# A change to a kernel

A Trainium2 kernel in raw Bass. Each change is traced through the code before it is run; then its result is given, and at the end why.

## The inputs

From the reference program:

~~~python
kernel_name = 'mk_seq_postln_d1_jaxref_r8_fb465f'
_drawn_inputs = setup_inputs
def setup_inputs(seed: int=0):
    np.random.seed(seed)
    _w = jnp.asarray
    def _L0_attn_setup():
        import jax, jax.numpy as jnp
        import numpy as np
        HEADS = 16
        DIM_HEAD = 64
        HEIGHT = 16
        KERNEL = 5
        DILATION = 1
        ALPHA = 32 ** 2
        def stable_softmax(t, axis=-1, alpha=ALPHA):
            t = t / alpha
            t = t - jax.lax.stop_gradient(jnp.max(t, axis=axis, keepdims=True))
            return jax.nn.softmax(t * alpha, axis=axis)
        key = jax.random.key(seed)
        ks = jax.random.split(key, 5)
        b, n, dim = (4, 4097, 128)
        inner = HEADS * DIM_HEAD
        x = jax.random.normal(ks[0], (b, n, dim), dtype=jnp.float32)
        w_qkv = jax.random.normal(ks[1], (dim, 3 * inner), dtype=jnp.float32) * dim ** (-0.5)
        w_out = jax.random.normal(ks[2], (inner, dim), dtype=jnp.float32) * inner ** (-0.5)
        b_out = jax.random.normal(ks[3], (dim,), dtype=jnp.float32) * 0.02
        w_th = jax.random.normal(ks[4], (HEADS, HEADS), dtype=jnp.float32) * HEADS ** (-0.5)
        return {'x': x, 'w_qkv': w_qkv, 'w_out': w_out, 'b_out': b_out, 'w_th': w_th}
    _L0_attn_in = _L0_attn_setup()
    def _L0_ffn_setup():
        import jax, jax.numpy as jnp
        import numpy as np
        EPS = 1e-08
        def _ternary_linear(x, w):
            alpha = jnp.mean(jnp.abs(w))
            w_t = jnp.sign(w) * (jnp.abs(w) > 0.5 * alpha).astype(w.dtype)
            w_q = w + jax.lax.stop_gradient(w_t - w)
            d = x.shape[-1]
            rms = jnp.sqrt(jnp.sum(x * x, axis=-1, keepdims=True)) / jnp.sqrt(jnp.asarray(d, x.dtype))
            x_norm = x / (rms + EPS)
            return jnp.einsum('bsd,fd->bsf', x_norm, w_q)
        key = jax.random.key(seed)
        k1, k2, k3 = jax.random.split(key, 3)
        d_model, d_ff = (128, 512)
        B, S = (4, 512)
        x = jax.random.normal(k1, (B, S, d_model), dtype=jnp.float32)
        w_up = jax.random.normal(k2, (d_ff, d_model), dtype=jnp.float32) * 0.02
        w_down = jax.random.normal(k3, (d_model, d_ff), dtype=jnp.float32) * 0.02
        return {'x': x, 'w_up': w_up, 'w_down': w_down}
    _L0_ffn_in = _L0_ffn_setup()
    _d = {'L0_attn_x': _L0_attn_in['x'], 'L0_attn_w_qkv': _L0_attn_in['w_qkv'], 'L0_attn_w_out': _L0_attn_in['w_out'], 'L0_attn_b_out': _L0_attn_in['b_out'], 'L0_attn_w_th': _L0_attn_in['w_th'], 'L0_ffn_w_up': _L0_ffn_in['w_up'], 'L0_ffn_w_down': _L0_ffn_in['w_down']}
    _x0 = _d['L0_attn_x']
    _d['L0_attn_x'] = jax.random.normal(jax.random.fold_in(jax.random.key(seed), 1), (2, 1024, 128), dtype=_x0.dtype)
    del _x0
    return _d
def setup_inputs(seed=0):
    import zlib
    import numpy as np
    out = dict(_drawn_inputs(seed))
    spreads = {}
    factors = {'L0_attn_b_out': 2.782}
    for name, (base, spread) in spreads.items():
        noise = np.random.default_rng([zlib.crc32(name.encode()), seed]).standard_normal(out[name].shape)
        drawn = base * np.exp(spread * noise) if base else spread * noise
        out[name] = jnp.asarray(drawn.astype(out[name].dtype))
    for name, factor in factors.items():
        out[name] = (out[name] * factor).astype(out[name].dtype)
    return out
~~~

## The kernel

This version passes the check below. Parts that the changes do not touch are left out, as marked.

~~~python
import concourse.bass as bass
from concourse import mybir
from contextlib import ExitStack
F32 = mybir.dt.float32
F32R = mybir.dt.float32r
BF16 = mybir.dt.bfloat16
ALU = mybir.AluOpType
ACT = mybir.ActivationFunctionType
AX = mybir.AxisListType
RADD = bass.bass_isa.ReduceOp.add
B, N, D = 2, 1024, 128
H, DH = 16, 64
INNER = H * DH
FF = 512
P = 128
BLK = 16
SEG = BLK + 1
WIN = 3 * SEG - 1
PITCH = 64
IL = 8
ITER_TOK = 512
ITERS = B * N // ITER_TOK
IBLK = ITER_TOK // BLK
CHUNK = 256
CBLK = CHUNK // BLK
CPAIR = CBLK // 2
STEP_BLK = 4
SLOTS = IBLK // STEP_BLK
TILES = 2 * STEP_BLK
NEG = -float(2.0 ** 100)
XCOLS = (IBLK + 2) * SEG
LEAD = 2 * BLK
XROWS = LEAD + ITER_TOK
SCALE = float(DH) ** -0.5
EPS_LN, EPS_RMS = 1e-5, 1e-8
TPI = ITER_TOK // P
NT = B * N // P
FT = FF // P
CONSTS = (-0.5, 0.5, -1.0, EPS_LN, EPS_RMS, 1.0 / FF)
MINUS_HALF, HALF, MINUS_ONE, C_EPS_LN, C_EPS_RMS, C_PER_FF = range(6)
def attention_ffn(nc, x, w_qkv, w_out, b_out, w_th, w_up, w_down, out, x_rows, bos_rows, pt_rows):
    ctx = ExitStack()
    with ctx:
        def sb(name, shape, dt=F32):
            return ctx.enter_context(nc.sbuf_tensor(name, shape, dt))
        def sem(name):
            return ctx.enter_context(nc.semaphore(name))
# ... lines 48 to 50 left out
        sel8 = sb("sel8", [P, IL])
        wth8 = sb("wth8", [P, H])
        kron = sb("kron", [P, P])
        zrow = sb("zrow", [LEAD, 2 * P])
        tsum = sb("tsum", [P, 8])
        v0T = sb("v0T", [P, 8 * B])
        consts = sb("consts", [P, len(CONSTS), TPI])
# ... lines 58 to 65 left out
        xq = sb("xq", [P, NT, P])
        with ExitStack() as queries:
            xTh = queries.enter_context(nc.sbuf_tensor("xTh", [P, B * N], F32R))
        attnT = sb("attnT", [P, B * N])
        xTl = sb("xTl", [P, B * N], F32R)
        xT17 = sb("xT17", [P, ITERS, IBLK + 2, SEG])
        xw = [sb(f"xw{i}", [P, CPAIR, 2, P], F32R) for i in range(2)]
        with ExitStack() as prep:
            def pb(name, shape, dt=F32):
                return prep.enter_context(nc.sbuf_tensor(name, shape, dt))
            wT = pb("wT", [P, 24, P])
            PT = pb("PT", [P, H, P])
# ... lines 78 to 80 left out
            R = pb("R", [P, H, P])
            w_ff = pb("w_ff", [P, 2, FF])
            tern = pb("tern", [P, 2, FF])
            xs = pb("xs", [P, NT, 2, P])
        with ExitStack() as attention:
            def ab(name, shape, dt=F32):
                return attention.enter_context(nc.sbuf_tensor(name, shape, dt))
# ... lines 88 to 91 left out
            AT = [ab(f"AT{i}", [P, 2, 512], F32R) for i in range(2)]
            Yb = [ab(f"Yb{i}", [P, CHUNK // IL, P]) for i in range(2)]
            E = [ab(f"E{i}", [P, TILES, PITCH]) for i in range(2)]
# ... lines 95 to 120 left out
        bank = [ctx.enter_context(nc.psum_tensor(f"bank{i}", [P, 512], F32)) for i in range(8)]
        S_BANK, Y_BANK, T_BANK, C_BANK, O_BANK = [0, 1], [2, 3], 4, [5, 6], 7
        s_xq = [sem(f"s_xq{i}") for i in range(2 * B)]
        s_wqkv = [sem(f"s_wqkv{c}") for c in range(3)]
        s_wout, s_small, s_wff = map(sem, ("s_wout", "s_small", "s_wff"))
        s_ident, s_pool, s_const, s_sel8, s_kron, s_zero = map(sem, (
            "s_ident", "s_pool", "s_const", "s_sel8", "s_kron", "s_zero"))
        s_fill, s_eva, s_evd = map(sem, ("s_fill", "s_evac_act", "s_evac_dve"))
        s_wop, s_xsh, s_xsl, s_pt, s_R = map(sem, ("s_wop", "s_xsh", "s_xsl", "s_pt", "s_R"))
        s_xrows = [sem(f"s_xrows{b}") for b in range(B)]
        s_asum, s_atot, s_thr, s_ternd, s_tern = map(sem, ("s_asum", "s_atot", "s_thr", "s_ternd", "s_tern"))
        s_mask, s_sel = sem("s_mask"), sem("s_sel")
        MASKS = 1 + 2 * 4 + 2
        s_win = [sem("s_win0"), sem("s_win1")]
        s_Y, s_Ye = sem("s_Y"), sem("s_Ye")
        s_S, s_max, s_sub, s_exp, s_sum, s_rec, s_norm = map(sem, (
            "s_S", "s_max", "s_sub", "s_exp", "s_sum", "s_rec", "s_norm"))
        s_T, s_ATh, s_ATl = map(sem, ("s_T", "s_ATh", "s_ATl"))
        s_C, s_CTh, s_CTl = map(sem, ("s_C", "s_CTh", "s_CTl"))
# ... lines 140 to 149 left out
        FILLS = ([("x", 0, 0, "AD")]
                 + [("w", i, (2, 3, 4, 5)[i], "ADAD"[i]) for i in range(4)]
                 + [("g", i, (6, 7, 0, 1)[i], "AD") for i in range(4)])
        BETWEEN = [[("x", 1, 4, "AD"), ("w", 4, 5, "A")],
                   [("w", 5, 6, "D"), ("p", 0, 4, "A"), ("p", 1, 5, "D")],
                   [("p", 2, 6, "A"), ("p", 3, 7, "D")],
                   [("x", 2, 4, "AD"), ("x", 3, 5, "AD")]]
        TAIL = ([("v0", 0, T_BANK, "D"), ("bos", 0, O_BANK, "D"), ("t", 0, 5, "A"), ("t", 1, 6, "D")]
                + [("m", i, O_BANK, "AD") for i in range(4)])
        LAG = 2
        IN_STEP = [TAIL[0:2], TAIL[2:4]] + [TAIL[4 + i:5 + i] for i in range(4)]
        ALLF = FILLS + sum(BETWEEN, []) + TAIL
        def fill_no(kind, i):
            return next(n for n, f in enumerate(ALLF) if f[:2] == (kind, i)) + 1
        def read_no(who, kind, i):
            return sum(who in f[3] for f in ALLF[:fill_no(kind, i)])
        def bank_free(eng, kind, i):
            n = fill_no(kind, i) - 1
            for before in reversed(ALLF[:n]):
                if before[2] == ALLF[n][2]:
                    if "A" in before[3]:
                        eng.wait_ge(s_eva, read_no("A", *before[:2]))
                    if "D" in before[3]:
                        eng.wait_ge(s_evd, read_no("D", *before[:2]))
                    return
        WDMAS = 2 * (3 + 1)
        XROW_DMAS = 1 + 2 * 2 + 1
        AHEAD_SUB = AHEAD_O = AHEAD_OE = 2
        AHEAD_S = AHEAD_HINV = AHEAD_DNE = 1
        AHEAD_C, AHEAD_CT, AHEAD_ATL = 9, 2 * (LAG + 1), LAG + 1
        AHEAD_T = AHEAD_ATH = AHEAD_NORM = LAG
        AHEAD_GELU = AHEAD_HT = AHEAD_HTL = AHEAD_SQ = AHEAD_BACK = 2
        AHEAD_OUT = AHEAD_Y2 = TPI + 1
        AHEAD_HRMS = 3
        STORES = 3
        AHEAD_STORE = 16 * STORES
        def since(I, j, d):
            return j >= d or I > 0
# ... lines 188 to 200 left out
        def f32(ap):
            return ap.bitcast(F32)
        block = ctx.enter_context(nc.Block())
        @block.sync
        def _(sp):
            def x_load(b):
                t0 = b * (NT // B)
                sp.dma_start(xq[:, t0:t0 + TPI, :], x[b, 1:1 + ITER_TOK, :].rearrange("(m p) c -> p m c", p=P)).then_inc(s_xq[2 * b], 16)
                if b == 0:
                    sp.dma_start(w_sb[1][:, :], w_qkv[:, INNER:2 * INNER]).then_inc(s_wqkv[1], 16)
                sp.dma_start(xq[:, t0 + TPI:t0 + 7, :], x[b, 1 + ITER_TOK:897, :].rearrange("(m p) c -> p m c", p=P)).then_inc(s_xq[2 * b + 1], 16)
                sp.dma_start(xq[0:127, t0 + 7, :], x[b, 897:1024, :]).then_inc(s_xq[2 * b + 1], 16)
            x_load(0)
            sp.dma_start(wo_sb[:, :, :], w_out.rearrange("(t p) n -> p t n", p=P)).then_inc(s_wout, 16)
            x_load(1)
            for k in range(IL):
                sp.dma_start(wth8[k:P:IL, :], w_th).then_inc(s_small, 16)
            sp.dma_start(b_sb[:, :], b_out.rearrange("(c o) -> c o", o=1)).then_inc(s_small, 16)
            for i in range(2):
                sp.dma_start(w_ff[:, i, :].rearrange("p (t d) -> p t d", t=FT) if i == 0 else w_ff[:, 1, :],
                             w_up.rearrange("(t p) d -> p t d", p=P) if i == 0 else w_down).then_inc(s_wff, 16)
            def rows_out(b):
                sp.dma_start(x_rows[2 * b, 0:LEAD, :], zrow[:, :]).then_inc(s_xrows[b], 16)
                for it in (2 * b, 2 * b + 1):
                    sp.dma_start(x_rows[it, LEAD:XROWS, :].rearrange("(m p) c -> p m c", p=P),
                                 xs[:, TPI * it:TPI * it + TPI, :, :].rearrange("p m s c -> p m (s c)")).then_inc(s_xrows[b], 16)
                    last = (b + 1) * (NT // B) - 1
                    sp.dma_start(bos_rows[it:it + 1, :], xs[127:128, last, :, :].rearrange("p s c -> p (s c)")).then_inc(s_xrows[b], 16)
                it = 2 * b + 1
                sp.dma_start(x_rows[it, 0:LEAD, :],
                             xs[P - LEAD:P, TPI * it - 1, :, :].rearrange("p s c -> p (s c)")).then_inc(s_xrows[b], 16)
            def window(I, par):
                for q in range(2):
                    for a in range(3):
                        m0, s0 = divmod(par * CHUNK + BLK * (q + a), 2 * BLK)
                        rows = x_rows.rearrange("i (m s) c -> i m s c", s=2 * BLK)
                        src = rows[I, m0:m0 + CPAIR, s0:s0 + BLK, :].rearrange("m r c -> r m c")
                        row = 64 * q + SEG * a
                        sp.dma_start(f32(xw[par][row:row + BLK, :, :, :]).rearrange("p m s c -> p m (s c)"),
                                     src).then_inc(s_win[par], 16)
                    row = 64 * q + BLK
                    sp.dma_start(f32(xw[par][row:row + SEG + 1:SEG, :, :, :]).rearrange("p m s c -> p m (s c)"),
                                 bos_rows[I, :].unsqueeze(0).unsqueeze(1).broadcast_to([2, CPAIR, 2 * P])).then_inc(s_win[par], 16)
            sp.wait_ge(s_zero, 1)
            sp.wait_ge(s_xsh, 1)
            sp.wait_ge(s_xsl, 1)
            rows_out(0)
            sp.wait_ge(s_eva, read_no("A", "p", 3))
            sp.wait_ge(s_evd, read_no("D", "p", 3))
            sp.dma_start(pt_rows.rearrange("g o c -> o g c"), PT[:, :, :]).then_inc(s_pt, 16)
            sp.wait_ge(s_xrows[0], 16 * XROW_DMAS)
            window(0, 0)
            window(0, 1)
            sp.wait_ge(s_pt, 16)
            sp.dma_start(R[:, :, :], pt_rows.rearrange("g (a b) c -> (g a) b c", a=IL)).then_inc(s_R, 16)
            sp.wait_ge(s_xsh, 2)
            sp.wait_ge(s_xsl, 2)
            rows_out(1)
            sp.wait_ge(s_xrows[1], 16 * XROW_DMAS)
            for I in range(1, ITERS):
                for par in range(2):
                    sp.wait_ge(s_C, AHEAD_C + 16 * I - 8 + 8 * par)
                    window(I, par)
            flat = out.rearrange("b n c -> (b n) c")
            sp.sem_inc(f_store, AHEAD_STORE)
            for b in range(B):
# ... lines 267 to 277 left out
        def _(pool):
            nc.gpsimd.memset(ident[:, :], 0.0).then_inc(s_pool, 1)
            pool.wait_ge(s_pool, 1)
            nc.gpsimd.affine_select(out=ident[:, :], in_=ident[:, :], compare_op=ALU.not_equal, fill=1.0,
                                    base=0, pattern=[[-1, P]], channel_multiplier=1).then_inc(s_ident, 1)
            nc.gpsimd.memset(zrow[:, :], 0.0).then_inc(s_zero, 1)
            nc.gpsimd.memset(xT17[:, 0:3:2, 0:2, 0:BLK], 0.0).then_inc(s_zero, 1)
            nc.gpsimd.memset(sel[:, :], 0.0).then_inc(s_const, 1)
            m = mask[:, :, :].rearrange("p v (r f q w) -> p v r f q w", r=2, f=2, q=2)
            nc.gpsimd.memset(mask[:, :, :], 0.0).then_inc(s_mask, 1)
            pool.wait_ge(s_mask, 1)
            n = 1
            for v in range(2):
# ... lines 291 to 297 left out
            for f in range(2):
                nc.gpsimd.memset(m[0:IL, 0, 0, f, :, 0:BLK], NEG)
                nc.gpsimd.memset(m[0:IL, 0, 0, f, 0, SEG:SEG + BLK], NEG).then_inc(s_mask, 1)
            for i in range(2):
                nc.gpsimd.memset(E[i][:, :, :], 0.0)
            for c, value in enumerate(CONSTS):
                nc.gpsimd.memset(consts[:, c, :], value)
            def x_low(b):
                t = slice(b * (NT // B), (b + 1) * (NT // B))
                pool.wait_ge(s_xsh, b + 1)
                nc.gpsimd.tensor_tensor(xs[:, t, 1, :], xq[:, t, :], xs[:, t, 0, :], ALU.subtract).then_inc(s_xsl, 1)
            pool.wait_ge(s_wout, 16)
            nc.gpsimd.tensor_copy(wo_p[:, :, :, :], wo_sb[:, :, :].rearrange("p t (b a) -> p t a b", a=IL)).then_inc(s_wop, 1)
            x_low(0)
            x_low(1)
            pool.wait_ge(s_asum, 2)
            nc.gpsimd.partition_all_reduce(tsum[:, 2:4], tsum[:, 0:2], P, RADD).then_inc(s_atot, 1)
            pool.sem_inc(s_norm, AHEAD_NORM)
            for I in range(ITERS):
                for j in range(SLOTS):
                    e = E[j % 2][:, :, 0:WIN]
                    pool.wait_ge(s_rec, SLOTS * I + j + 1)
                    nc.gpsimd.tensor_tensor(e, e, rc[j % 2][:, :].unsqueeze(2).broadcast_to([P, TILES, WIN]),
                                            ALU.mult).then_inc(s_norm, 1)
            tt = nc.gpsimd.tensor_tensor
            pool.sem_inc(f_hrms, AHEAD_HRMS)
            pool.sem_inc(f_hinv, AHEAD_HINV)
            def scale(g):
                pool.wait_ge(f_var, 4 * g + 4)
                tt(tiny[:, 0, :], mv[:, :, 1], consts[:, C_EPS_LN, :], ALU.add).then_inc(f_eps, 1)
                pool.wait_ge(f_eps, g + 1)
                tt(rstd[:, :], tiny[:, 0, :], consts[:, MINUS_HALF, :], ALU.pow).then_inc(f_rstd, 1)
            def up_scale(g):
# ... lines 331 to 364 left out
        def _(act):
            copy = lambda o, i, **k: nc.scalar.activation(o, i, ACT.Copy, **k)
            act.dma_start(w_sb[0][:, :], w_qkv[:, 0:INNER]).then_inc(s_wqkv[0], 16)
            for b in range(B):
                act.dma_start(xq[127:128, (b + 1) * (NT // B) - 1, :], x[b, 0:1, :]).then_inc(s_xq[2 * b + 1], 16)
            act.dma_start(w_sb[2][:, :], w_qkv[:, 2 * INNER:3 * INNER]).then_inc(s_wqkv[2], 16)
            def fills(fs):
                for kind, i, bk, who in fs:
                    if "A" not in who:
                        continue
                    act.wait_ge(s_fill, fill_no(kind, i))
                    if kind == "x":
                        copy(xTh[:, 512 * i:512 * (i + 1)], bank[bk][:, :]).then_inc(s_eva, 1)
                        if i % 2 == 1:
                            t = slice(i // 2 * (NT // B), (i // 2 + 1) * (NT // B))
                            copy(xs[:, t, 0, :].bitcast(F32R), xq[:, t, :]).then_inc(s_xsh, 1)
                    elif kind == "w":
                        copy(wT[:, 4 * i:4 * i + 4, :], bank[bk][:, :].rearrange("p (t c) -> p t c", t=4)).then_inc(s_eva, 1)
                    elif kind == "g":
                        hs = heads(i)
                        copy(Gh[:, hs[0]:hs[-1] + 1:2, :], bank[bk][:, :].rearrange("p (t c) -> p t c", t=4),
                             scale=SCALE).then_inc(s_eva, 1)
                    elif kind == "p":
                        hs = heads(i)
                        copy(PT[:, hs[0]:hs[-1] + 1:2, :], bank[bk][:, :].rearrange("p (t c) -> p t c", t=4)).then_inc(s_eva, 1)
                    elif kind == "m":
                        o = Mh[:, :, 32 * i:32 * i + 32].rearrange("p h (a b) -> p a h b", b=IL)
                        copy(o, bank[bk][:, :].rearrange("p (a h b) -> p a h b", a=4, b=IL)).then_inc(s_eva, 1)
                    elif kind == "t":
                        copy(wuT[:, :], bank[bk][:, :]).then_inc(s_eva, 1)
# ... lines 395 to 411 left out
            for I in range(ITERS):
                for j in range(SLOTS):
                    if j == 1 + LAG:
                        act.wait_ge(s_O, AHEAD_O + 2 * I - 1)
                    if j == 5 + LAG:
                        act.wait_ge(s_O, AHEAD_O + 2 * I)
                    if I == 0 and j == LAG:
                        for b in range(B):
                            act.wait_ge(s_xrows[b], 16 * XROW_DMAS)
                        act.wait_ge(s_pt, 16)
                    if since(I, j, LAG + 1):
                        ct_hi(j, 16 * I + 2 * (j - LAG - 1))
# ... lines 424 to 504 left out
        def _(dve):
# ... lines 506 to 508 left out
            def fills(fs):
                for kind, i, bk, who in fs:
                    if "D" not in who:
                        continue
                    dve.wait_ge(s_fill, fill_no(kind, i))
                    if kind == "x":
                        dve.wait_ge(s_eva, read_no("A", kind, i))
                        v.tensor_copy(xT17[:, i, 2:IBLK + 2, 0:BLK], bank[bk][:, :].rearrange("p (u s) -> p u s", s=BLK))
                        if i % 2 == 0:
                            v.tensor_copy(xT17[:, i + 1, 0:2, 0:BLK],
                                          bank[bk][:, 512 - LEAD:512].rearrange("p (u s) -> p u s", s=BLK))
                        else:
                            v.tensor_copy(xT17[:, i - 1:i + 1, :, BLK],
                                          bank[bk][:, 511:512].unsqueeze(2).broadcast_to([P, 2, IBLK + 2]))
                        o = slice(512 * i, 512 * (i + 1))
                        v.tensor_tensor(xTl[:, o], bank[bk][:, :], f32(xTh[:, o]), ALU.subtract).then_inc(s_evd, 1)
                    elif kind == "w":
                        v.tensor_copy(wT[:, 4 * i:4 * i + 4, :], bank[bk][:, :].rearrange("p (t c) -> p t c", t=4)).then_inc(s_evd, 1)
                    elif kind == "g":
                        hs = heads(i)
                        o = slice(hs[0], hs[-1] + 1, 2)
                        dve.wait_ge(s_eva, read_no("A", kind, i))
                        v.scalar_tensor_tensor(out=Gl[:, o, :], in0=bank[bk][:, :].rearrange("p (t c) -> p t c", t=4),
                                               scalar=SCALE, in1=f32(Gh[:, o, :]), op0=ALU.mult,
                                               op1=ALU.subtract).then_inc(s_evd, 1)
                    elif kind == "p":
                        hs = heads(i)
                        v.tensor_copy(PT[:, hs[0]:hs[-1] + 1:2, :], bank[bk][:, :].rearrange("p (t c) -> p t c", t=4)).then_inc(s_evd, 1)
                    elif kind == "m":
                        o = slice(32 * i, 32 * i + 32)
                        dve.wait_ge(s_eva, read_no("A", kind, i))
                        v.tensor_tensor(Ml[:, :, o].rearrange("p h (a b) -> p a h b", b=IL),
                                        bank[bk][:, :].rearrange("p (a h b) -> p a h b", a=4, b=IL),
                                        f32(Mh[:, :, o]).rearrange("p h (a b) -> p a h b", b=IL),
                                        ALU.subtract).then_inc(s_evd, 1)
                    elif kind == "t":
                        v.tensor_copy(wdT[:, :, :], bank[bk][:, :].rearrange("p (t c) -> p t c", t=4)).then_inc(s_evd, 1)
                    elif kind == "v0":
                        v.tensor_copy(v0T[:, :], bank[bk][:, 0:16]).then_inc(s_evd, 1)
                    elif kind == "bos":
                        v.tensor_copy(bosT[:, :], bank[bk][:, 0:B]).then_inc(s_evd, 1)
            fills(FILLS)
            dve.wait_ge(s_const, 1)
            v.tensor_copy(sel[0:IL, :].rearrange("p (h k) -> p h k", k=IL),
                          ident[0:IL, 0:IL].unsqueeze(1).broadcast_to([IL, H, IL])).then_inc(s_sel, 1)
            for fs in BETWEEN:
                fills(fs)
            dve.wait_ge(s_small, 16 * (IL + 1))
            dve.wait_ge(s_sel8, 1)
            v.tensor_tensor(kron[:, :].rearrange("p (h k) -> p h k", k=IL),
                            wth8[:, :].unsqueeze(2).broadcast_to([P, H, IL]),
                            sel8[:, :].unsqueeze(1).broadcast_to([P, H, IL]), ALU.mult).then_inc(s_kron, 1)
            dve.wait_ge(s_wff, 32)
            for k in range(2):
                v.tensor_reduce(tsum[:, k:k + 1], w_ff[:, k, :], AX.X, ALU.add, apply_absolute_value=True).then_inc(s_asum, 1)
            def ternary():
                dve.wait_ge(s_atot, 1)
                v.tensor_scalar(tsum[:, 4:6], tsum[:, 2:4], 1.0 / (FF * D), 0.5, ALU.mult, ALU.mult).then_inc(s_thr, 1)
                v.tensor_scalar(tsum[:, 6:8], tsum[:, 2:4], 1.0 / (FF * D), -0.5, ALU.mult, ALU.mult).then_inc(s_thr, 1)
                dve.wait_ge(s_thr, 2)
                for k in range(2):
                    v.tensor_scalar(tern[:, k, :], w_ff[:, k, :], tsum[:, 6 + k:7 + k], None, ALU.is_lt).then_inc(s_ternd, 1)
                dve.wait_ge(s_ternd, 2)
                for k in range(2):
                    v.scalar_tensor_tensor(out=w_ff[:, k, :], in0=w_ff[:, k, :], scalar=tsum[:, 4 + k:5 + k],
                                           in1=tern[:, k, :], op0=ALU.is_gt, op1=ALU.subtract).then_inc(s_tern, 1)
# ... lines 575 to 709 left out
        def _(pe):
# ... lines 711 to 720 left out
            def fills(fs):
                for kind, i, bk, who in fs:
                    bank_free(pe, kind, i)
                    bnk = bank[bk]
                    if kind in "gp" and i % 2 == 0:
                        even = bnk
                        continue
                    if kind == "x":
                        if i == 0:
                            pe.wait_ge(s_ident, 1)
                        pe.wait_ge(s_xq[i], 48 if i % 2 else 16)
                        for k in range(4):
                            ins = nc.tensor.transpose(bnk[:, P * k:P * k + P], xq[:, 4 * i + k, :], ident[:, :])
                    elif kind == "w":
                        pe.wait_ge(s_wqkv[i // 2], 16)
                        for k in range(4):
                            c = P * (4 * (i % 2) + k)
                            ins = nc.tensor.transpose(bnk[:, P * k:P * k + P], w_sb[i // 2][:, c:c + P], ident[:, :])
                    elif kind == "g":
                        if i == 1:
                            pe.wait_ge(s_eva, read_no("A", "w", 2))
                            pe.wait_ge(s_evd, read_no("D", "w", 3))
                        for k in range(4):
                            h, lo, hi = heads(i - 1)[k] // 2, slice(0, DH), slice(DH, P)
                            pair = mm(even[:, P * k:P * k + P], wT[lo, h, :], wT[lo, 8 + h, :], start=True, stop=True)
                            ins = mm(bnk[:, P * k:P * k + P], wT[hi, h, :], wT[hi, 8 + h, :], start=True, stop=True)
                        pair.then_inc(s_fill, 1)
                    elif kind == "p":
                        if i == 1:
                            pe.wait_ge(s_wop, 1)
                            pe.wait_ge(s_eva, read_no("A", "w", 4))
                            pe.wait_ge(s_evd, read_no("D", "w", 5))
                        for k in range(4):
                            h, lo, hi = heads(i - 1)[k] // 2, slice(0, DH), slice(DH, P)
                            pair = mm(even[:, P * k:P * k + P], wo_p[lo, h, :, :].rearrange("p a b -> p (a b)"),
                                      wT[lo, 16 + h, :], start=True, stop=True)
                            ins = mm(bnk[:, P * k:P * k + P], wo_p[hi, h, :, :].rearrange("p a b -> p (a b)"),
                                     wT[hi, 16 + h, :], start=True, stop=True)
                        pair.then_inc(s_fill, 1)
                    elif kind == "m":
                        if i == 0:
                            pe.wait_ge(s_R, 16)
                            pe.wait_ge(s_kron, 1)
                        for k in range(4):
                            ins = mm(bnk[:, P * k:P * k + P], R[:, 4 * i + k, :], kron[:, :], start=True, stop=True)
                    elif kind == "t":
                        pe.wait_ge(s_tern, 2)
                        for k in range(4):
                            ins = nc.tensor.transpose(bnk[:, P * k:P * k + P], w_ff[:, i, P * k:P * k + P], ident[:, :])
                    elif kind == "v0":
                        for k in range(8):
                            c = P * k
                            ins = mm(bnk[:, 2 * k:2 * k + 2], w_sb[2][:, c:c + P], xT17[:, 0:3:2, 0, BLK], start=True, stop=True)
                    elif kind == "bos":
                        pe.wait_ge(s_evd, read_no("D", "v0", 0))
                        for k in range(8):
                            ins = mm(bnk[:, 0:2], wo_sb[:, k, :], v0T[:, 2 * k:2 * k + 2], start=(k == 0), stop=(k == 7))
                    ins.then_inc(s_fill, 1)
            fills(FILLS)
            for b in range(8):
                if b % 4 == 0:
                    pe.wait_ge(s_eva, read_no("A", "g", 1 + b // 2))
                    pe.wait_ge(s_evd, read_no("D", "g", 1 + b // 2))
                if b >= 2:
                    pe.wait_ge(s_Ye, b - 1)
                y_part(b % 2, slice(0, CHUNK), 2 * b)
                if b % 2 == 1:
                    fills(BETWEEN[b // 2])
            pe.wait_ge(s_evd, read_no("D", "x", 3))
            pe.wait_ge(s_zero, 2)
            pe.wait_ge(s_mask, MASKS)
            pe.wait_ge(s_sel, 1)
# ... lines 793 to 823 left out
            for I in range(ITERS):
                for j in range(SLOTS):
                    k = j % 2
                    if since(I, j, LAG):
                        pe.wait_ge(s_ATl, AHEAD_ATL + SLOTS * I + j - LAG)
                        transposes(j, SLOTS * I + j + 1 - LAG)
                    pe.wait_ge(s_sub, AHEAD_SUB + SLOTS * I + j - 1)
                    if j % 4 == 0:
                        pe.wait_ge(s_Ye, 16 * I + 2 * j + 8)
# ... lines 833 to 854 left out
                    if j < len(IN_STEP):
                        if I < 1:
                            fills(IN_STEP[j])
                    if j == LAG:
                        pe.wait_ge(s_eva, read_no("A", "t", 0))
                        pe.wait_ge(s_evd, read_no("D", "t", 1))
                    if j == 4 + LAG:
                        pe.wait_ge(s_eva, read_no("A", "m", 3))
                        pe.wait_ge(s_evd, read_no("D", "m", 3))
                    if since(I, j, 4 + LAG):
                        n, p = divmod(j + 4 - LAG, 4)
# ... lines 866 to 869 left out
                    if since(I, j, LAG):
                        pe.wait_ge(s_ATl, AHEAD_ATL + SLOTS * I + j + 1 - LAG)
                        pe.wait_ge(s_CTl, AHEAD_CT + 16 * I + 2 * (j - LAG))
                        if (j - LAG) % 4 == 0:
                            pe.wait_ge(s_win[j // 4], 16 * WDMAS * (I + 1))
                        c_part(j)
            last = SLOTS * ITERS
            for j in range(LAG):
                pe.wait_ge(s_ATl, AHEAD_ATL + last + j - LAG)
                transposes(j, last + j + 1 - LAG)
                o_part(4 - LAG + j, 0)
# ... lines 881 to 952 left out
_INS = ["L0_attn_x", "L0_attn_w_qkv", "L0_attn_w_out", "L0_attn_b_out", "L0_attn_w_th", "L0_ffn_w_up", "L0_ffn_w_down"]
def kernel(**inputs):
# ... lines 955 to 958 left out
    arrays, args = {}, []
    for name in _INS:
        a = np.ascontiguousarray(inputs[name])
        arrays[f"in_{name}"] = a
        args.append(nc.dram_tensor(f"in_{name}", a.shape, mybir.dt.from_np(a.dtype), kind="ExternalInput").ap())
    out = nc.dram_tensor("out", (B, N, D), F32, kind="ExternalOutput").ap()
    x_rows = nc.dram_tensor("x_rows", (ITERS, XROWS, 2 * D), F32, kind="Internal").ap()
    bos_rows = nc.dram_tensor("bos_rows", (ITERS, 2 * D), F32, kind="Internal").ap()
    pt_rows = nc.dram_tensor("pt_rows", (H, P, P), F32, kind="Internal").ap()
    attention_ffn(nc, *args, out, x_rows, bos_rows, pt_rows)
    r = run_bass_kernel_spmd(nc, [arrays], core_ids=[0])
    return r.results[0]["out"]
~~~

## The check

Each version is built for the chip and then run in the instruction-level simulator with its race detector on. The run must end, and the outputs must be finite and agree with the reference within bounds. A version can fail by a data race, a semaphore race, a deadlock, NaN or inf, wrong values, a read of memory that it has not written, or a refusal by the build. The simulator fills memory that was never written with NaN and refuses most reads of bytes that still belong to an earlier tile.

## Change 1, to the kernel above

~~~diff
--- before.py
+++ after.py
@@ -38,7 +38,7 @@
 FT = FF // P
 CONSTS = (-0.5, 0.5, -1.0, EPS_LN, EPS_RMS, 1.0 / FF)
 MINUS_HALF, HALF, MINUS_ONE, C_EPS_LN, C_EPS_RMS, C_PER_FF = range(6)
-def attention_ffn(nc, x, w_qkv, w_out, b_out, w_th, w_up, w_down, out, x_rows, bos_rows, pt_rows):
+def attention_ffn(nc, x, w_qkv, w_out, b_out, w_th, w_up, w_down, out, pt_rows):
     ctx = ExitStack()
     with ctx:
         def sb(name, shape, dt=F32):
@@ -51,7 +51,9 @@
         sel8 = sb("sel8", [P, IL])
         wth8 = sb("wth8", [P, H])
         kron = sb("kron", [P, P])
-        zrow = sb("zrow", [LEAD, 2 * P])
+        zrow = sb("zrow", [LEAD, P])
+        ones = sb("ones", [P, P])
+        x0T = sb("x0T", [P, B])
         tsum = sb("tsum", [P, 8])
         v0T = sb("v0T", [P, 8 * B])
         consts = sb("consts", [P, len(CONSTS), TPI])
@@ -70,6 +72,7 @@
         xTl = sb("xTl", [P, B * N], F32R)
         xT17 = sb("xT17", [P, ITERS, IBLK + 2, SEG])
         xw = [sb(f"xw{i}", [P, CPAIR, 2, P], F32R) for i in range(2)]
+        raw = sb("raw", [P, CPAIR, P])
         with ExitStack() as prep:
             def pb(name, shape, dt=F32):
                 return prep.enter_context(nc.sbuf_tensor(name, shape, dt))
@@ -81,7 +84,6 @@
             R = pb("R", [P, H, P])
             w_ff = pb("w_ff", [P, 2, FF])
             tern = pb("tern", [P, 2, FF])
-            xs = pb("xs", [P, NT, 2, P])
         with ExitStack() as attention:
             def ab(name, shape, dt=F32):
                 return attention.enter_context(nc.sbuf_tensor(name, shape, dt))
@@ -126,12 +128,11 @@
         s_ident, s_pool, s_const, s_sel8, s_kron, s_zero = map(sem, (
             "s_ident", "s_pool", "s_const", "s_sel8", "s_kron", "s_zero"))
         s_fill, s_eva, s_evd = map(sem, ("s_fill", "s_evac_act", "s_evac_dve"))
-        s_wop, s_xsh, s_xsl, s_pt, s_R = map(sem, ("s_wop", "s_xsh", "s_xsl", "s_pt", "s_R"))
-        s_xrows = [sem(f"s_xrows{b}") for b in range(B)]
-        s_asum, s_atot, s_thr, s_ternd, s_tern = map(sem, ("s_asum", "s_atot", "s_thr", "s_ternd", "s_tern"))
+        s_wop, s_x0T, s_raw0, s_pt, s_R = map(sem, ("s_wop", "s_x0T", "s_raw0", "s_pt", "s_R"))
+        s_asum, s_thr, s_ternd, s_tern = map(sem, ("s_asum", "s_thr", "s_ternd", "s_tern"))
         s_mask, s_sel = sem("s_mask"), sem("s_sel")
         MASKS = 1 + 2 * 4 + 2
-        s_win = [sem("s_win0"), sem("s_win1")]
+        s_raw, s_xwh, s_xwl, s_ones = map(sem, ("s_raw", "s_xw_high", "s_xw_low", "s_ones"))
         s_Y, s_Ye = sem("s_Y"), sem("s_Ye")
         s_S, s_max, s_sub, s_exp, s_sum, s_rec, s_norm = map(sem, (
             "s_S", "s_max", "s_sub", "s_exp", "s_sum", "s_rec", "s_norm"))
@@ -151,14 +152,18 @@
                  + [("w", i, (2, 3, 4, 5)[i], "ADAD"[i]) for i in range(4)]
                  + [("g", i, (6, 7, 0, 1)[i], "AD") for i in range(4)])
         BETWEEN = [[("x", 1, 4, "AD"), ("w", 4, 5, "A")],
-                   [("w", 5, 6, "D"), ("p", 0, 4, "A"), ("p", 1, 5, "D")],
-                   [("p", 2, 6, "A"), ("p", 3, 7, "D")],
-                   [("x", 2, 4, "AD"), ("x", 3, 5, "AD")]]
-        TAIL = ([("v0", 0, T_BANK, "D"), ("bos", 0, O_BANK, "D"), ("t", 0, 5, "A"), ("t", 1, 6, "D")]
-                + [("m", i, O_BANK, "AD") for i in range(4)])
+                   [("w", 5, 6, "D")],
+                   [("p", 0, 7, "A"), ("p", 1, 1, "D")],
+                   [("p", 2, 4, "A"), ("p", 3, 5, "D")]]
+        IN_STEP = [[("a", 0, 6, "D"), ("v0", 0, 7, "D")],
+                   [("bos", 0, 6, "D"), ("x", 2, 5, "AD"), ("x", 3, 7, "AD")],
+                   [], [], [], []]
+        T_STEP, M_STEPS = 1, (2, 3, 4, 5)
+        IN_STEP[T_STEP] += [("t", 0, 4, "A"), ("t", 1, 6, "D")]
+        for i, j in enumerate(M_STEPS):
+            IN_STEP[j].append(("m", i, 7, "AD"))
         LAG = 2
-        IN_STEP = [TAIL[0:2], TAIL[2:4]] + [TAIL[4 + i:5 + i] for i in range(4)]
-        ALLF = FILLS + sum(BETWEEN, []) + TAIL
+        ALLF = FILLS + sum(BETWEEN, []) + sum(IN_STEP, [])
         def fill_no(kind, i):
             return next(n for n, f in enumerate(ALLF) if f[:2] == (kind, i)) + 1
         def read_no(who, kind, i):
@@ -172,8 +177,17 @@
                     if "D" in before[3]:
                         eng.wait_ge(s_evd, read_no("D", *before[:2]))
                     return
-        WDMAS = 2 * (3 + 1)
-        XROW_DMAS = 1 + 2 * 2 + 1
+        def pieces(I, par):
+            n = 0
+            for q in range(2):
+                for a in range(3):
+                    d = q + a - 2
+                    s0 = 1 + (I % 2) * ITER_TOK + par * CHUNK + BLK * d
+                    n += 2 if s0 < 1 or s0 + CHUNK > N else 1
+            n += (I % 2 and par) + 2 * (I % 2 == 0 and par == 0)
+            return n
+        def landed(I, par):
+            return 16 * sum(pieces(*divmod(c, 2)) for c in range(2 * I + par + 1))
         AHEAD_SUB = AHEAD_O = AHEAD_OE = 2
         AHEAD_S = AHEAD_HINV = AHEAD_DNE = 1
         AHEAD_C, AHEAD_CT, AHEAD_ATL = 9, 2 * (LAG + 1), LAG + 1
@@ -213,54 +227,48 @@
             x_load(0)
             sp.dma_start(wo_sb[:, :, :], w_out.rearrange("(t p) n -> p t n", p=P)).then_inc(s_wout, 16)
             x_load(1)
-            for k in range(IL):
-                sp.dma_start(wth8[k:P:IL, :], w_th).then_inc(s_small, 16)
+            sp.dma_start(wth8[:, :], w_th.unsqueeze(1).broadcast_to([H, IL, H])).then_inc(s_small, 16)
             sp.dma_start(b_sb[:, :], b_out.rearrange("(c o) -> c o", o=1)).then_inc(s_small, 16)
             for i in range(2):
                 sp.dma_start(w_ff[:, i, :].rearrange("p (t d) -> p t d", t=FT) if i == 0 else w_ff[:, 1, :],
                              w_up.rearrange("(t p) d -> p t d", p=P) if i == 0 else w_down).then_inc(s_wff, 16)
-            def rows_out(b):
-                sp.dma_start(x_rows[2 * b, 0:LEAD, :], zrow[:, :]).then_inc(s_xrows[b], 16)
-                for it in (2 * b, 2 * b + 1):
-                    sp.dma_start(x_rows[it, LEAD:XROWS, :].rearrange("(m p) c -> p m c", p=P),
-                                 xs[:, TPI * it:TPI * it + TPI, :, :].rearrange("p m s c -> p m (s c)")).then_inc(s_xrows[b], 16)
-                    last = (b + 1) * (NT // B) - 1
-                    sp.dma_start(bos_rows[it:it + 1, :], xs[127:128, last, :, :].rearrange("p s c -> p (s c)")).then_inc(s_xrows[b], 16)
-                it = 2 * b + 1
-                sp.dma_start(x_rows[it, 0:LEAD, :],
-                             xs[P - LEAD:P, TPI * it - 1, :, :].rearrange("p s c -> p (s c)")).then_inc(s_xrows[b], 16)
             def window(I, par):
+                b = I // 2
                 for q in range(2):
                     for a in range(3):
-                        m0, s0 = divmod(par * CHUNK + BLK * (q + a), 2 * BLK)
-                        rows = x_rows.rearrange("i (m s) c -> i m s c", s=2 * BLK)
-                        src = rows[I, m0:m0 + CPAIR, s0:s0 + BLK, :].rearrange("m r c -> r m c")
-                        row = 64 * q + SEG * a
-                        sp.dma_start(f32(xw[par][row:row + BLK, :, :, :]).rearrange("p m s c -> p m (s c)"),
-                                     src).then_inc(s_win[par], 16)
-                    row = 64 * q + BLK
-                    sp.dma_start(f32(xw[par][row:row + SEG + 1:SEG, :, :, :]).rearrange("p m s c -> p m (s c)"),
-                                 bos_rows[I, :].unsqueeze(0).unsqueeze(1).broadcast_to([2, CPAIR, 2 * P])).then_inc(s_win[par], 16)
+                        s0 = 1 + (I % 2) * ITER_TOK + par * CHUNK + BLK * (q + a - 2)
+                        own = slice(64 * q + SEG * a, 64 * q + SEG * a + BLK)
+                        if s0 < 1:
+                            sp.dma_start(raw[own, 0, :], zrow[0:BLK, :]).then_inc(s_raw, 16)
+                            first, last = 1, CPAIR
+                        elif s0 + CHUNK > N:
+                            rest = min(BLK, N - s0 - (CPAIR - 1) * 2 * BLK)
+                            tail = s0 + (CPAIR - 1) * 2 * BLK
+                            sp.dma_start(raw[own.start:own.start + rest, CPAIR - 1, :], x[b, tail:tail + rest, :]).then_inc(s_raw, 16)
+                            if rest < BLK:
+                                sp.dma_start(raw[own.stop - 1:own.stop, CPAIR - 1, :], x[b, 0:1, :]).then_inc(s_raw, 16)
+                            first, last = 0, CPAIR - 1
+                        else:
+                            first, last = 0, CPAIR
+                        src = x[b, s0 + 2 * BLK * first:s0 + 2 * BLK * last, :].rearrange("(m s) c -> s m c", s=2 * BLK)
+                        sp.dma_start(raw[own, first:last, :], src[0:BLK]).then_inc(s_raw, 16)
+                    if I % 2 == 0 and par == 0:
+                        row = 64 * q + BLK
+                        sp.dma_start(raw[row:row + SEG + 1:SEG, :, :],
+                                     x[b, 0, :].unsqueeze(0).unsqueeze(1).broadcast_to([2, CPAIR, P])).then_inc(s_raw, 16)
             sp.wait_ge(s_zero, 1)
-            sp.wait_ge(s_xsh, 1)
-            sp.wait_ge(s_xsl, 1)
-            rows_out(0)
-            sp.wait_ge(s_eva, read_no("A", "p", 3))
+            sp.wait_ge(s_raw0, 1)
+            window(0, 0)
+            sp.wait_ge(s_eva, read_no("A", "p", 2))
             sp.wait_ge(s_evd, read_no("D", "p", 3))
             sp.dma_start(pt_rows.rearrange("g o c -> o g c"), PT[:, :, :]).then_inc(s_pt, 16)
-            sp.wait_ge(s_xrows[0], 16 * XROW_DMAS)
-            window(0, 0)
-            window(0, 1)
             sp.wait_ge(s_pt, 16)
             sp.dma_start(R[:, :, :], pt_rows.rearrange("g (a b) c -> (g a) b c", a=IL)).then_inc(s_R, 16)
-            sp.wait_ge(s_xsh, 2)
-            sp.wait_ge(s_xsl, 2)
-            rows_out(1)
-            sp.wait_ge(s_xrows[1], 16 * XROW_DMAS)
-            for I in range(1, ITERS):
+            for I in range(ITERS):
                 for par in range(2):
-                    sp.wait_ge(s_C, AHEAD_C + 16 * I - 8 + 8 * par)
-                    window(I, par)
+                    if I > 0 or par > 0:
+                        sp.wait_ge(s_xwl, 2 * I + par)
+                        window(I, par)
             flat = out.rearrange("b n c -> (b n) c")
             sp.sem_inc(f_store, AHEAD_STORE)
             for b in range(B):
@@ -281,8 +289,10 @@
             nc.gpsimd.affine_select(out=ident[:, :], in_=ident[:, :], compare_op=ALU.not_equal, fill=1.0,
                                     base=0, pattern=[[-1, P]], channel_multiplier=1).then_inc(s_ident, 1)
             nc.gpsimd.memset(zrow[:, :], 0.0).then_inc(s_zero, 1)
+            nc.gpsimd.memset(raw[:, :, :], 0.0).then_inc(s_raw0, 1)
             nc.gpsimd.memset(xT17[:, 0:3:2, 0:2, 0:BLK], 0.0).then_inc(s_zero, 1)
             nc.gpsimd.memset(sel[:, :], 0.0).then_inc(s_const, 1)
+            nc.gpsimd.memset(ones[:, :], 1.0).then_inc(s_ones, 1)
             m = mask[:, :, :].rearrange("p v (r f q w) -> p v r f q w", r=2, f=2, q=2)
             nc.gpsimd.memset(mask[:, :, :], 0.0).then_inc(s_mask, 1)
             pool.wait_ge(s_mask, 1)
@@ -302,16 +312,22 @@
                 nc.gpsimd.memset(E[i][:, :, :], 0.0)
             for c, value in enumerate(CONSTS):
                 nc.gpsimd.memset(consts[:, c, :], value)
-            def x_low(b):
-                t = slice(b * (NT // B), (b + 1) * (NT // B))
-                pool.wait_ge(s_xsh, b + 1)
-                nc.gpsimd.tensor_tensor(xs[:, t, 1, :], xq[:, t, :], xs[:, t, 0, :], ALU.subtract).then_inc(s_xsl, 1)
+            used = slice(0, 64 + WIN)
+            def rows_high(I, par):
+                n = 2 * I + par
+                pool.wait_ge(s_raw, landed(I, par))
+                if n >= 2:
+                    pool.wait_ge(s_C, AHEAD_C + 8 * (n - 1))
+                nc.gpsimd.tensor_copy(xw[par][used, :, 0, :], raw[used, :, :]).then_inc(s_xwh, 1)
+            def rows_low(I, par):
+                n = 2 * I + par
+                pool.wait_ge(s_xwh, n + 1)
+                nc.gpsimd.tensor_tensor(xw[par][used, :, 1, :], raw[used, :, :], f32(xw[par][used, :, 0, :]),
+                                        ALU.subtract).then_inc(s_xwl, 1)
             pool.wait_ge(s_wout, 16)
             nc.gpsimd.tensor_copy(wo_p[:, :, :, :], wo_sb[:, :, :].rearrange("p t (b a) -> p t a b", a=IL)).then_inc(s_wop, 1)
-            x_low(0)
-            x_low(1)
-            pool.wait_ge(s_asum, 2)
-            nc.gpsimd.partition_all_reduce(tsum[:, 2:4], tsum[:, 0:2], P, RADD).then_inc(s_atot, 1)
+            rows_high(0, 0)
+            rows_low(0, 0)
             pool.sem_inc(s_norm, AHEAD_NORM)
             for I in range(ITERS):
                 for j in range(SLOTS):
@@ -319,6 +335,11 @@
                     pool.wait_ge(s_rec, SLOTS * I + j + 1)
                     nc.gpsimd.tensor_tensor(e, e, rc[j % 2][:, :].unsqueeze(2).broadcast_to([P, TILES, WIN]),
                                             ALU.mult).then_inc(s_norm, 1)
+                    ahead = 2 * I + (j + 4) // 4
+                    if j % 4 == 3 and ahead < 2 * ITERS:
+                        rows_high(*divmod(ahead, 2))
+                    if j % 4 == 0 and ahead - 1 > 0:
+                        rows_low(*divmod(ahead - 1, 2))
             tt = nc.gpsimd.tensor_tensor
             pool.sem_inc(f_hrms, AHEAD_HRMS)
             pool.sem_inc(f_hinv, AHEAD_HINV)
@@ -368,6 +389,8 @@
             for b in range(B):
                 act.dma_start(xq[127:128, (b + 1) * (NT // B) - 1, :], x[b, 0:1, :]).then_inc(s_xq[2 * b + 1], 16)
             act.dma_start(w_sb[2][:, :], w_qkv[:, 2 * INNER:3 * INNER]).then_inc(s_wqkv[2], 16)
+            for b in range(B):
+                act.dma_start(x0T[:, b:b + 1], x[b, 0, :].unsqueeze(1)).then_inc(s_x0T, 16)
             def fills(fs):
                 for kind, i, bk, who in fs:
                     if "A" not in who:
@@ -375,9 +398,6 @@
                     act.wait_ge(s_fill, fill_no(kind, i))
                     if kind == "x":
                         copy(xTh[:, 512 * i:512 * (i + 1)], bank[bk][:, :]).then_inc(s_eva, 1)
-                        if i % 2 == 1:
-                            t = slice(i // 2 * (NT // B), (i // 2 + 1) * (NT // B))
-                            copy(xs[:, t, 0, :].bitcast(F32R), xq[:, t, :]).then_inc(s_xsh, 1)
                     elif kind == "w":
                         copy(wT[:, 4 * i:4 * i + 4, :], bank[bk][:, :].rearrange("p (t c) -> p t c", t=4)).then_inc(s_eva, 1)
                     elif kind == "g":
@@ -415,9 +435,7 @@
                         act.wait_ge(s_O, AHEAD_O + 2 * I - 1)
                     if j == 5 + LAG:
                         act.wait_ge(s_O, AHEAD_O + 2 * I)
-                    if I == 0 and j == LAG:
-                        for b in range(B):
-                            act.wait_ge(s_xrows[b], 16 * XROW_DMAS)
+                    if I == 0 and j == LAG + 1:
                         act.wait_ge(s_pt, 16)
                     if since(I, j, LAG + 1):
                         ct_hi(j, 16 * I + 2 * (j - LAG - 1))
@@ -543,6 +561,11 @@
                                         ALU.subtract).then_inc(s_evd, 1)
                     elif kind == "t":
                         v.tensor_copy(wdT[:, :, :], bank[bk][:, :].rearrange("p (t c) -> p t c", t=4)).then_inc(s_evd, 1)
+                    elif kind == "a":
+                        v.tensor_scalar(tsum[:, 4:6], bank[bk][:, 0:2], 1.0 / (FF * D), 0.5, ALU.mult, ALU.mult).then_inc(s_thr, 1)
+                        v.tensor_scalar(tsum[:, 6:8], bank[bk][:, 0:2], 1.0 / (FF * D), -0.5, ALU.mult, ALU.mult).then_inc(s_thr, 1)
+                        dve.wait_ge(s_thr, 2)
+                        dve.sem_inc(s_evd, 1)
                     elif kind == "v0":
                         v.tensor_copy(v0T[:, :], bank[bk][:, 0:16]).then_inc(s_evd, 1)
                     elif kind == "bos":
@@ -553,7 +576,7 @@
                           ident[0:IL, 0:IL].unsqueeze(1).broadcast_to([IL, H, IL])).then_inc(s_sel, 1)
             for fs in BETWEEN:
                 fills(fs)
-            dve.wait_ge(s_small, 16 * (IL + 1))
+            dve.wait_ge(s_small, 32)
             dve.wait_ge(s_sel8, 1)
             v.tensor_tensor(kron[:, :].rearrange("p (h k) -> p h k", k=IL),
                             wth8[:, :].unsqueeze(2).broadcast_to([P, H, IL]),
@@ -562,10 +585,6 @@
             for k in range(2):
                 v.tensor_reduce(tsum[:, k:k + 1], w_ff[:, k, :], AX.X, ALU.add, apply_absolute_value=True).then_inc(s_asum, 1)
             def ternary():
-                dve.wait_ge(s_atot, 1)
-                v.tensor_scalar(tsum[:, 4:6], tsum[:, 2:4], 1.0 / (FF * D), 0.5, ALU.mult, ALU.mult).then_inc(s_thr, 1)
-                v.tensor_scalar(tsum[:, 6:8], tsum[:, 2:4], 1.0 / (FF * D), -0.5, ALU.mult, ALU.mult).then_inc(s_thr, 1)
-                dve.wait_ge(s_thr, 2)
                 for k in range(2):
                     v.tensor_scalar(tern[:, k, :], w_ff[:, k, :], tsum[:, 6 + k:7 + k], None, ALU.is_lt).then_inc(s_ternd, 1)
                 dve.wait_ge(s_ternd, 2)
@@ -767,14 +786,23 @@
                         pe.wait_ge(s_tern, 2)
                         for k in range(4):
                             ins = nc.tensor.transpose(bnk[:, P * k:P * k + P], w_ff[:, i, P * k:P * k + P], ident[:, :])
+                    elif kind == "a":
+                        pe.wait_ge(s_asum, 2)
+                        pe.wait_ge(s_ones, 1)
+                        ins = mm(bnk[:, 0:2], ones[:, :], tsum[:, 0:2], start=True, stop=True)
                     elif kind == "v0":
+                        pe.wait_ge(s_x0T, 16 * B)
                         for k in range(8):
-                            c = P * k
-                            ins = mm(bnk[:, 2 * k:2 * k + 2], w_sb[2][:, c:c + P], xT17[:, 0:3:2, 0, BLK], start=True, stop=True)
+                            for lo in (0, 64):
+                                c = P * k + lo
+                                ins = mm(bnk[lo:lo + 64, 2 * k:2 * k + 2], w_sb[2][:, c:c + 64], x0T[:, :],
+                                         start=True, stop=True)
                     elif kind == "bos":
                         pe.wait_ge(s_evd, read_no("D", "v0", 0))
                         for k in range(8):
-                            ins = mm(bnk[:, 0:2], wo_sb[:, k, :], v0T[:, 2 * k:2 * k + 2], start=(k == 0), stop=(k == 7))
+                            for lo in (0, 64):
+                                ins = mm(bnk[lo:lo + 64, 0:2], wo_sb[:, k, lo:lo + 64], v0T[:, 2 * k:2 * k + 2],
+                                         start=(k == 0), stop=(k == 7), skip_group_check=True)
                     ins.then_inc(s_fill, 1)
             fills(FILLS)
             for b in range(8):
@@ -786,7 +814,7 @@
                 y_part(b % 2, slice(0, CHUNK), 2 * b)
                 if b % 2 == 1:
                     fills(BETWEEN[b // 2])
-            pe.wait_ge(s_evd, read_no("D", "x", 3))
+            pe.wait_ge(s_evd, read_no("D", "x", 1))
             pe.wait_ge(s_zero, 2)
             pe.wait_ge(s_mask, MASKS)
             pe.wait_ge(s_sel, 1)
@@ -824,6 +852,9 @@
             for I in range(ITERS):
                 for j in range(SLOTS):
                     k = j % 2
+                    if I == 0 and j == LAG:
+                        pe.wait_ge(s_eva, read_no("A", "t", 0))
+                        pe.wait_ge(s_evd, read_no("D", "t", 1))
                     if since(I, j, LAG):
                         pe.wait_ge(s_ATl, AHEAD_ATL + SLOTS * I + j - LAG)
                         transposes(j, SLOTS * I + j + 1 - LAG)
@@ -855,9 +886,6 @@
                     if j < len(IN_STEP):
                         if I < 1:
                             fills(IN_STEP[j])
-                    if j == LAG:
-                        pe.wait_ge(s_eva, read_no("A", "t", 0))
-                        pe.wait_ge(s_evd, read_no("D", "t", 1))
                     if j == 4 + LAG:
                         pe.wait_ge(s_eva, read_no("A", "m", 3))
                         pe.wait_ge(s_evd, read_no("D", "m", 3))
@@ -871,7 +899,7 @@
                         pe.wait_ge(s_ATl, AHEAD_ATL + SLOTS * I + j + 1 - LAG)
                         pe.wait_ge(s_CTl, AHEAD_CT + 16 * I + 2 * (j - LAG))
                         if (j - LAG) % 4 == 0:
-                            pe.wait_ge(s_win[j // 4], 16 * WDMAS * (I + 1))
+                            pe.wait_ge(s_xwl, (SLOTS * I + j - LAG) // 4 + 1)
                         c_part(j)
             last = SLOTS * ITERS
             for j in range(LAG):
@@ -962,9 +990,7 @@
         arrays[f"in_{name}"] = a
         args.append(nc.dram_tensor(f"in_{name}", a.shape, mybir.dt.from_np(a.dtype), kind="ExternalInput").ap())
     out = nc.dram_tensor("out", (B, N, D), F32, kind="ExternalOutput").ap()
-    x_rows = nc.dram_tensor("x_rows", (ITERS, XROWS, 2 * D), F32, kind="Internal").ap()
-    bos_rows = nc.dram_tensor("bos_rows", (ITERS, 2 * D), F32, kind="Internal").ap()
     pt_rows = nc.dram_tensor("pt_rows", (H, P, P), F32, kind="Internal").ap()
-    attention_ffn(nc, *args, out, x_rows, bos_rows, pt_rows)
+    attention_ffn(nc, *args, out, pt_rows)
     r = run_bass_kernel_spmd(nc, [arrays], core_ids=[0])
     return r.results[0]["out"]
~~~

### Trace

1. Hunks in order.
- Signature: `x_rows` and `bos_rows` go, in the call too.
- Buffers: `zrow` shrinks to [32,128]; `ones`, `x0T` and `raw` [P,8,128] (4 KiB per partition) are added; `xs` (16 KiB) leaves `prep`.
- Semaphores: `s_x0T, s_raw0, s_raw, s_xwh, s_xwl, s_ones` replace `s_xsh, s_xsl, s_xrows, s_atot, s_win`.
- Fill tables: p0–p3 on banks 7, 1, 4, 5; x2, x3 move into step 1 on banks 5, 7; new `a` on 6, then v0 on 7, bos on 6, t on 4 and 6, m on 7.
- `pieces` and `landed` count DMAs.
- SP: one `wth8` DMA; windows load into `raw`.
- Pool: two memsets, `rows_high`, `rows_low`; the all-reduce goes.
- ACT: `x0T` loads; the xrows waits go; the `s_pt` wait moves to LAG+1.
- DVE: `a` computes the thresholds; `ternary` loses its head; `s_small` becomes 32.
- PE: `a`, split v0 and bos, moved t wait, x1 instead of x3 wait, `s_xwl` wait.

2. Does `pieces` match the DMAs of `window`?
- (0,0): s0 is -31, -15, 1 for q=0 and -15, 1, 17 for q=1. Three are below 1 and issue two DMAs each, giving 9, plus two start-row DMAs: 11. `pieces` gives 9 + 2 = 11.
- (0,1): s0 runs from 225 to 273, so 6 and 6. (1,0): 481 to 529, so 6.
- (1,1): 737, 753, 769 and 753, 769, 785. 769+256=1025 exceeds 1024, and rest = min(16, 31) = 16, so two DMAs. At 785 rest = 15, so three. Issued: 1+1+2+1+2+3 = 10. `pieces`: 9 + 1 = 10.

The counts agree.

3. Are rows in bounds and right? At s0=-31 the source is x[1:225], seven groups of 32 into `raw[own, 1:8]`. At 785 the tail is x[1009:1024], 15 rows, and row 0 goes to the sixteenth partition, which matches `xq[127]` holding `x[b,0]`. Start rows are 16, 33, 80, 97, rewritten when the batch changes. Pad rows 50–63 are zero from the `raw` memset, ordered by `s_raw0`. No two DMAs of a window share bytes.

4. Can `raw` be overwritten early? Window n waits `s_xwl` ≥ n, which is n low parts finished. Each low part waits `s_xwh` ≥ n+1, so the high part has read too. One window is in flight at a time and the wait is for the cumulative total. The Trainium skill's page on DMA warns that two DMAs sharing a semaphore can satisfy an intermediate count; here only full sums are waited for.

5. Can `xw` be overwritten early, or does Pool block? `rows_high(n)` for n≥2 waits 9 + 8(n-1), which equals the removed wait 9 + 16I - 8 + 8par. Pool issues high n after norm of slot 4n-1: n=1 at slot 3, n=4 at 15, n=7 at 27. It needs slots through 4n-5, whose C is at PE step 4n-3, and those need only norms already issued. Low n follows norm 4n. PE asks `s_xwl` ≥ n+1 at step 4n+2: j=2 of I=0 asks 1, j=6 of I=1 asks 4, j=6 of I=3 asks 8. PE issues slot 4n's S before that step, so Pool can reach the low part. Window 1 waits on p and `s_pt`, which finish without Pool's loop. No cycle.

6. Bank by bank. Bank 7: g1, p0, v0, x3, m0; each passes through `bank_free`, m0 waiting both readers of x3. Bank 6: w5, a, bos, t1. Bank 5: w4, p3, x2, then C at step 2. Bank 4: x1, p2, t0, then T at step 2. The moved wait before `transposes` asks A through t0 and D through t1, which include x2 and x3. The O bank waits m3.

7. Bank 1: p1 is read by DVE, yet `read_no("D","x",1)` after the loop does not cover it. Does S of slot 1 collide? At step 0 `a` waits `s_asum` 2; DVE issues those reduces after every BETWEEN fill, and its queue is strict FIFO. Slot 1 is later than step 0. The `s_sub` wait, `AHEAD_SUB + SLOTS * I + j - 1`, fits S of slot j, not one ahead. The S lines themselves are left out. Slot 0 uses bank 0, last used by g2 and waited for at b=4.

8. x2, x3 later: are they ready? The m0 fill at step 2 waits for both readers of x3, long before iteration 2. v0 no longer reads `xT17`; it reads `x0T`, with both DMAs waited for at 32.

9. v0 and bos in halves: outputs start at partitions 0 and 64. By the Trainium skill's PSUM page, `first_mm` clears only the quadrants written, so the bos groups for quadrants 0–1 and 2–3 can interleave. `skip_group_check` goes through `mm`, whose definition is left out.

10. `a`: all-ones by `tsum[:,0:2]` gives the column sums on every partition, as the all-reduce did. Operands are gated by `s_asum` and `s_ones`. DVE waits `s_thr` 2 before `sem_inc(s_evd, 1)`, so the count means completion. `ternary` now has no wait of its own, so it must come after `a` on DVE. Its call is in left-out lines; earlier it had to precede t in step 1. A call before step 0's fills would read unwritten `tsum[:,6:8]`. The printed lines do not show it.

11. Removed waits. `s_atot` had also told DVE that Pool's `E` memsets were over. `s_wop` now carries that: its copy follows the memsets on Pool, PE waits it at p1, and `s_fill` passes it on. Before `sem_inc(s_norm)` Pool also waits `s_xwh`. ACT's xrows waits guarded `xs`, which is gone. `s_pt` guards `PT` against aliased attention buffers; it now stands just before `ct_hi`. Whether an ACT write at step 2 touches those bytes depends on left-out shapes.

12. `wth8`: [128,16] from a [16,8,16] broadcast. Order h*8+k gives `w_th[h]`, as the eight strided DMAs did, and the count is 32. The shapes differ in rank with equal element count; whether the builder takes that is not shown. Pool writes to `xw` as F32R cover partitions 0–113 from SBUF, legal as to memory; later rows were not written by the old windows either.

13. Weighing. No printed line yields a certain fault. The riskiest new access is S of slot 1 in bank 1 after p1, closed by `pe.wait_ge(s_asum, 2)` in step 0. Open risks are the place of `ternary`, the alias behind `s_pt`, and the `wth8` shapes. The forecast is a pass.

Verdict before the run: it passes the check (chance of passing: 70 in 100).

### Result

The version passed the check. It also gave the right result on a Trainium2 chip.

## Why change 1 passed

A near version failed with a data race:

~~~text
PsumBankConflict: PSUM bank conflict (core 0): PE WRITE(bank4) and the earlier Activation READ(bank4) both use PSUM bank 4, partitions 0-31, and nothing orders them: the earlier instruction is Activation instruction #34 and engine PE is only synchronized with Activation instructions through #30.
Prior Instruction I-494 : ACT Activation wait:S[s_fill]>=22 out=[dt.float32r@wuT_set:[[512, 128], [1, 512]]] in=[dt.float32@bank4_set:[[512, 128], [1, 512]], 0, 1, 0] func=ActivationFunctionType.Copy  update:S[s_evac_act]++1
[cut]
~~~

From that version to this one:

~~~diff
--- before.py
+++ after.py
@@ -853,4 +853,7 @@
                 for j in range(SLOTS):
                     k = j % 2
+                    if I == 0 and j == LAG:
+                        pe.wait_ge(s_eva, read_no("A", "t", 0))
+                        pe.wait_ge(s_evd, read_no("D", "t", 1))
                     if since(I, j, LAG):
                         pe.wait_ge(s_ATl, AHEAD_ATL + SLOTS * I + j - LAG)
@@ -884,7 +887,4 @@
                         if I < 1:
                             fills(IN_STEP[j])
-                    if j == LAG:
-                        pe.wait_ge(s_eva, read_no("A", "t", 0))
-                        pe.wait_ge(s_evd, read_no("D", "t", 1))
                     if j == 4 + LAG:
                         pe.wait_ge(s_eva, read_no("A", "m", 3))
~~~

The change puts fill `("t", 0, 4, "A")` on bank 4. `T_BANK` is also 4, and `transposes(j, ...)` first runs at I=0, j=2, since `since(0, 2, LAG)` holds. Fill t0 belongs to step 1, so ACT may still be copying bank 4 into `wuT`. The moved block answers this: `pe.wait_ge(s_eva, read_no("A", "t", 0))` now stands ahead of `transposes` at j == LAG. Recounted, t0 is the 22nd fill and the 14th ACT read, so PE waits for the copy itself.

The near version had the same wait only after `fills(IN_STEP[j])`, behind `transposes`. Its message names an ACT copy into `wuT` with `S[s_fill]>=22`, the t0 copy, against a PE write to bank4. PE was ordered only through Activation #30, while the copy is #34. The PE instruction is cut; it is likely a transpose of step 2.

In the kernel before the change the late wait was enough. There t0 and t1 sat in banks 5 and 6, written next by C after the wait, and bank 4 held v0, whose DVE read the bos fill awaited in step 0.

The deciding rule is the Trainium skill's PSUM page: two engines must not touch one bank and quadrant together. The checker's message enforces it.

The trace in hindsight. Step 6 decided it: it pairs t0 with T on bank 4 and names the moved wait before `transposes`. Step 13 ranks bank 1 after p1 as riskiest instead, though the near run shows bank 4 failing when its wait comes after `transposes`. Recounted DMA counts (11, 6, 6, 10), `s_xwl` values and bank orders hold. One sentence is false: step 10 says that `ternary` has no wait of its own, but it keeps `dve.wait_ge(s_ternd, 2)`; only its waits for the sums and thresholds went. Step 7 placed S of slot 1, whose lines are left out, by the printed `s_sub` wait; steps 9, 10, 11 and 12 left open `mm`, the call of `ternary`, the bytes behind `s_pt` and the `wth8` shapes. The passing run settles these for the simulator, and the chip run gave the right result.

To carry over. When fills are moved to other PSUM banks, recheck each later writer of the new bank and quadrant: a wait that covers the fill's reader must come before that write in the writing engine's program, not merely in the same step.
